# A change to a kernel

A Trainium2 kernel in raw Bass. Each change is traced through the code before it is run; then its result is given, and at the end why.

## The inputs

The reference program's inputs, by name, type and shape:

~~~text
x: float32 [16, 256, 256]
ctx_1024: float32 [16, 256, 256]
mask_BxS2_if1: int32 [16, 256]
L0_attn_w_qkv: float32 [768, 256]
L0_attn_w_proj: float32 [256, 256]
L0_attn_q_norm_w: float32 [16]
L0_attn_k_norm_w: float32 [16]
L0_xattn_Wq: float32 [256, 256]
L0_xattn_Wk: float32 [256, 256]
L0_xattn_Wv: float32 [256, 256]
L0_xattn_Wo: float32 [256, 256]
L0_ffn_routing_token: float32 [256]
L0_ffn_gamma_l: float32 [256]
L0_ffn_w1_l: float32 [128, 256]
L0_ffn_b1_l: float32 [128]
L0_ffn_w2_l: float32 [256, 128]
L0_ffn_b2_l: float32 [256]
L0_ffn_gamma_h: float32 [256]
L0_ffn_w1_h: float32 [1024, 256]
L0_ffn_b1_h: float32 [1024]
L0_ffn_w2_h: float32 [256, 1024]
L0_ffn_b2_h: float32 [256]
~~~

## The kernel

This version passes the check below. Parts that the changes do not touch are left out, as marked.

~~~python
from contextlib import ExitStack
import numpy as np
import concourse.bass as bass
from concourse import mybir
B, T, D, H = 16, 256, 256, 16
HD = D // H
P = 128
TT = T // P
C = D // P
HC = P // HD
TERMS_Q = (0, 0, 0, 1, 1, 2)
TERMS_K = (0, 1, 2, 0, 1, 0)
# ... lines 13 to 18 left out
HG = 4
NG = H // HG
NB = T // VW
PG = NG // C
# ... lines 23 to 26 left out
def build(nc, io):
# ... lines 28 to 31 left out
    with ctx:
        def sb(name, shape, dt=f32):
            return ctx.enter_context(nc.sbuf_tensor(name, shape, dt))
        def sem(name):
            return ctx.enter_context(nc.semaphore(name))
# ... lines 37 to 52 left out
        maski = sb("maski", [B, T], i32); maskf = sb("maskf", [B, T]); maskb = sb("maskb", [B, T], bf16)
        xT = sb("xT", [P, C, T]); xTp = [sb(f"xT{part}", [P, C, T], f32r) for part in ("high", "low")]
        ctxT = sb("ctxT", [P, C, T]); ctxp = [sb(f"ctx{part}", [P, C, T], f32r) for part in ("high", "low")]
        x1T = sb("x1T", [P, C, T])
        xnh = sb("xnh", [P, C, T], f32r); xnl = sb("xnl", [P, C, T], f32r)
        x0 = sb("x0", [P, TT, D]); x1c = sb("x1c", [P, TT, D])
        y = [None, sb("y1", [P, TT, D]), sb("y2", [P, TT, D]), sb("y3", [P, TT, D])]
        st = [None] + [sb(f"st{a}", [P, TT, 6]) for a in (1, 2, 3)]
        mv = [None] + [sb(f"mv{a}", [P, TT, 2]) for a in (1, 2, 3)]
        rstd = [None] + [sb(f"rstd{a}", [P, TT]) for a in (1, 2, 3)]
        ve = [None] + [sb(f"ve{a}", [P, TT]) for a in (1, 2, 3)]
        nmean3 = sb("nmean3", [P, TT])
        xo = [None, sb("x1", [P, TT, D]), sb("x2", [P, TT, D]), sb("x3", [P, TT, D])]
        sq = sb("sq", [P, TT, 2 * D]); ss = sb("ss", [P, TT, 2 * H]); rr = sb("rr", [P, TT, 2 * H]); ms = sb("ms", [P, TT, 2 * H]); nt = sb("nt", [P, TT, 2 * H])
        qn = sb("qn", [P, TT, 2 * D]); rot = sq; qc = sb("qc", [P, TT, 2 * D]); qr = sb("qr", [P, TT, 2 * D])
        xn = sb("xn", [P, TT, D])
        part2 = sb("part2", [P, TT]); ss2 = sb("ss2", [P, TT])
        x2b = sb("x2b", [P, TT, D]); rr2 = sb("rr2", [P, TT]); ssm = sb("ssm", [P, TT])
        warm = sb("warm", [P, 1])
        minus_half = sb("minus_half", [P, TT])
        nat = [None] + [[sb(f"nat{a}{s}", [P, 3, C * T], bf16) for s in "qk"] for a in (1, 2)]
        rest = sb("rest", [P, C * T])
        stk = [None] + [[sb(f"stk{a}{s}", [K_ALL, H, T], bf16) for s in "qk"] for a in (1, 2)]
        va1 = [sb(f"va1{n}", [P, TT, H, VW]) for n in "ab"]; va2 = sb("va2", [P, TT, H, VW])
        mx3 = sb("mx3", [P, H, 3])
        mx2 = sb("mx2", [P, TT, H])
        nm = [None] + [sb(f"nm{a}", [P, TT, H]) for a in (1, 2)]
        nr = [None] + [sb(f"nr{a}", [P, TT, H]) for a in (1, 2)]
# ... lines 81 to 87 stand in the diff
        g = sb("g", [P, FCH, T])
        b2 = y[3]
        staged = pr[:, :, :].rearrange("p h t -> p (h t)")
        wqk1raw = staged[:, 0:2 * C * D].rearrange("p (c n) -> p c n", c=C)
        wv1raw = staged[:, 2 * C * D:3 * C * D].rearrange("p (c n) -> p c n", c=C)
        wk2raw, wv2raw = [staged[:, n * C * D:(n + 1) * C * D].rearrange("p (c n) -> p c n", c=C) for n in (3, 4)]
        w1raw = g[:, :, :].rearrange("p j t -> p (j t)").rearrange("p (c n) -> p c n", c=C)
        kb = nc.dram_tensor("kb", [B, T], bf16)
        bank = [ctx.enter_context(nc.psum_tensor(f"bank{i}", [P, 512], f32)) for i in range(8)]
        bankb = [bk[:, :].bitcast(bf16) for bk in bank]
        OT_BANK, FFN_BANK = 3, 4
        QK1_BANK, V_BANK = (4, 7), (None, 5, 7)
        X1T_BANK, XNT_BANK = 6, 7
        MAX_BANK = (None, 3, 7)
        PROJ_BANK = (None, 6, 7)
        SPLIT_BANK = (None, (5, 6), (6, 5))
        HIDDEN_BANK = (4, 3)
        def two(name):
            return [None, sem(name + "1"), sem(name + "2")]
        s_xhigh = sem("xT_high_ready"); s_xlow = sem("xT_low_ready"); s_whalf = sem("self_weights_halved"); s_chalf = sem("cross_weights_halved"); s_chigh = sem("ctx_high_ready"); s_clow = sem("ctx_low_ready")
        s_wqk1 = sem("wqk1_loaded"); s_wself = sem("self_weights_loaded"); s_wcross = sem("cross_weights_loaded"); s_wffn = sem("ffn_weights_loaded")
        s_const = sem("consts_ready"); s_mask = sem("keybias_step"); s_rows = sem("fixed_rows_ready")
        s_table = sem("rope_table_step"); s_scaled = sem("ffn_weights_scaled"); s_halved = sem("w1_high_ready"); s_w1 = sem("w1_halves_ready"); s_xnhigh = sem("xn_high_ready")
        s_kb = sem("keybias_stored"); s_pool = sem("pool_step")
        s_xT = sem("xT_loaded"); s_ctxT = sem("ctxT_loaded"); s_x0 = sem("x0_loaded")
        s_qk1 = sem("qk1_ready"); s_sq = sem("squares_ready"); s_ss = sem("dve_ss");
        s_qn = sem("qn_ready"); s_rot = sem("pool_rot"); s_rope = sem("rope_ready")
        s_v = two("v_ready"); s_va = two("va_ready")
        s_nat = two("nat_ready"); s_hi = two("hi_ready"); s_rest = two("dve_rest"); s_mid = two("dve_mid")
        s_split = two("split_ready"); s_stk = two("stack_loaded")
# ... lines 118 to 124 stand in the diff
        s_bn = [None] + [sem(f"dve_bn{a}") for a in (1, 2, 3)]
        s_mv = [None] + [sem(f"dve_mv{a}") for a in (1, 2, 3)]
        s_rs = [None] + [sem(f"dve_rs{a}") for a in (1, 2, 3)]
        s_ve = [None] + [sem(f"var{a}_ready") for a in (1, 2, 3)]
        s_x = [None] + [sem(f"x{a}_ready") for a in (1, 2, 3)]
        s_nm3 = sem("negated_mean3_ready"); s_x1t = sem("x1T_ready"); s_x1T = sem("x1T_copied")
        s_p2 = sem("dve_part2"); s_ss2 = sem("dve_ss2"); s_sc2 = sem("scale2_ready"); s_ssm = sem("ssm_ready"); s_xn = sem("xn_ready")
        s_xnt = sem("xnT_ready"); s_xnT = sem("xnT_low_ready"); s_x2b = sem("x2b_ready"); s_x1c = sem("x1c_ready"); s_new = sem("dve_newton")
        s_h = sem("hidden_ready"); s_g = sem("gelu_ready"); s_out = sem("out_stored"); s_warm = sem("exp_table_loaded")
        def wait(eng, s, value):
            if isinstance(value, int) and value <= 0:
                return
            eng.wait_ge(s, value)
        def wait_apart(eng, *waits):
            for s, value in waits:
                wait(eng, s, value)
        def tokens(dram, b):
            return dram[bass.ds(b, 1)].rearrange("o (t p) d -> p (o t) d", p=P)
        def dims(dram, b):
            return dram[bass.ds(b, 1)].rearrange("o (c p) t -> p (o c) t", p=P)
        def first(b):
            return isinstance(b, int) and b == 0
        def starting(b):
            return b == 0
        def live(b):
            return not isinstance(b, int) or 0 <= b < B
# ... lines 151 to 153 left out
        turns = [turn for i in range(B + 1) for turn in (("S", 1, i), ("S", 2, i - 1), ("T", 1, i), ("T", 2, i - 1))
                 if 0 <= turn[2] < B]
        RING = (0, 1, 2)
        def ring_bank(kind, a, b, h):
            return bank[RING[(H * turns.index((kind, a, b)) + h) % len(RING)]]
# ... lines 159 to 198 left out
        def _(sp):
# ... lines 200 to 217 left out
            def stacks(a, b):
                if a == 2 and (first(b) or b == B - 1):
                    sp.wait_ge(s_st[1], H * (b + 1))
                elif a == 2 or b > 1:
                    sp.wait_ge(s_st[a], H * b)
                if a == 2:
                    if first(b):
                        sp.wait_ge(s_rows, 3)
                    load(stack_of(2, b)[1][ROW_BIAS:ROW_BIAS + 1, :, :],
                         kb.ap()[bass.ds(b, 1), :].rearrange("o (h t) -> o h t", h=1).to_broadcast([1, H, T]), s_stk[2])
# ... lines 228 to 230 left out
            def maxima(a, b):
                sp.wait_ge(s_mT[a], b + 1)
                load(stack_of(a, b)[0][ROW_MAX:ROW_MAX + 3, :, :], mT[a][:, :], s_ml[a])
            def step(i):
# ... lines 235 to 240 left out
                if live(s):
                    maxima(1, s)
                if live(c):
                    maxima(2, c)
# ... lines 245 to 258 left out
        def _(pe):
# ... lines 260 to 276 left out
            def four_transposes(k, src):
                for c in range(C):
                    for t in range(TT):
                        last = nc.tensor.transpose(bank[k][:, c * T + t * P:c * T + (t + 1) * P],
                                                   src[:, t, c * P:(c + 1) * P], idf[:, :])
                return last
            def qk1(b, t):
# ... lines 284 to 289 left out
                elif t == 1 and live(b - 3):
                    pe.wait_ge(s_mT[2], b - 2)
                halves_proj(bank[QK1_BANK[t]][:, :], xTp, t, wqk1, 2 if first(b) else 0).then_inc(s_qk1, 1)
            def v1(b):
# ... lines 294 to 297 left out
                elif live(b - 1):
                    pe.wait_ge(s_rest[1], 2 * (b - 1) + 1)
                for t in range(TT):
                    last = halves_proj(bank[V_BANK[1]][:, t * D:(t + 1) * D], xTp, t, wv1)
# ... lines 302 to 305 left out
            def k2(b):
# ... lines 307 to 311 left out
                elif live(b - 1):
                    pe.wait_ge(s_rest[2], 2 * (b - 1) + 1)
                for m in range(C):
                    out = bank[SPLIT_BANK[2][1]][:, m * T:(m + 1) * T]
# ... lines 316 to 319 left out
            def v2(b):
                if live(b - 1):
                    pe.wait_ge(s_y[2], b)
                elif live(b + 2):
                    pe.wait_ge(s_qn, TT * (b + 3))
                for t in range(TT):
                    last = halves_proj(bank[V_BANK[2]][:, t * D:(t + 1) * D], ctxp, t, wv2)
                last.then_inc(s_v[2], 1)
            def q2(b):
                pe.wait_ge(s_x1T, b + 1)
                for c in range(C):
                    last = dim_proj(bank[SPLIT_BANK[2][0]][:, c * T:(c + 1) * T], wq2, c * P, x1T)
                last.then_inc(s_nat[2], 1)
            def transpose_xn(b):
                pe.wait_ge(s_xn, TT * (b + 1))
                if live(b + 1):
                    pe.wait_ge(s_mT[2], b + 2)
                four_transposes(XNT_BANK, xn).then_inc(s_xnt, 1)
            def hidden(b, j):
                if j == 0:
                    if first(b):
                        pe.wait_ge(s_w1, 1)
                    pe.wait_ge(s_xnT, b + 1)
                    if live(b + 4):
                        pe.wait_ge(s_qn, TT * (b + 4) + 1)
                    else:
# ... lines 346 to 352 stand in the diff
                    pe.wait_ge(s_g, FCH * b + j - 1)
                out = bank[HIDDEN_BANK[j % 2]][:, 0:T]
                products = [(w, x, c) for w, x in ((w1h, xnh), (w1h, xnl), (w1l, xnh)) for c in range(C)]
                for n, (w, x, c) in enumerate(products):
                    last = mm(out, w[:, c, j * P:(j + 1) * P], x[:, c, :], n == 0, n == len(products) - 1)
                last.then_inc(s_h, 1)
            def transpose_qk1(b):
                pe.wait_ge(s_rope, TT * (b + 1))
                pe.wait_ge(s_va[1], b + 1)
                four_transposes(SPLIT_BANK[1][0], qr[:, :, 0:D]).then_inc(s_nat[1], 1)
                if live(b - 2):
                    pe.wait_ge(s_rest[2], 2 * (b - 1))
                wait(pe, s_rest[1], 2 * b)
                four_transposes(SPLIT_BANK[1][1], qr[:, :, D:2 * D]).then_inc(s_nat[1], 1)
            def scores(a, b, h):
                if h == 0:
                    if a == 1 and b <= 1:
                        pe.wait_ge(s_rows, 3 * (b + 1))
                    pe.wait_ge(s_stk[a], 16 * NSTK[a] * (b + 1))
                wait_ring(pe, "S", a, b, h)
                out = ring_bank("S", a, b, h)
                q, kk = stack_of(a, b)
                on_pe = a in MASKED_ON_PE
                if on_pe:
                    blocks = out[:, 0:3 * P].rearrange("p (k t) -> p k t", k=3)
                    mm(blocks[:, 0:3:2, :], idb[:, :], cmaskb[:, :, :], True, False, True)
                mm(out[:, 0:P], q[0:K_MAX, h, 0:P], kk[0:K_MAX, h, 0:P], not on_pe, not on_pe, True)
                mm(out[:, P:3 * P], q[0:K_MAX, h, P:T], kk[0:K_MAX, h, :], not on_pe, True, True)\
                    .then_inc(s_s[a], 1)
            def transpose_max(a, b):
                pe.wait_ge(s_mp[a], b + 1)
                if a == 2:
                    pe.wait_ge(s_va[2], b + 1)
                else:
# ... lines 387 to 394 stand in the diff
            def scores_t(a, b, h):
                if h == 0:
                    pe.wait_ge(s_ml[a], 16 * (b + 1))
                wait_ring(pe, "T", a, b, h)
                out = ring_bank("T", a, b, h)
                q, kk = stack_of(a, b)
                mm(out[:, 0:T], kk[0:K_ALL, h, 0:P], q[0:K_ALL, h, :], True, True)
                mm(out[:, T:3 * P], kk[0:K_ALL, h, P:T], q[0:K_ALL, h, P:T], True, True).then_inc(s_st[a], 1)
            def values(a, b, gr):
                pe.wait_ge(s_prob[a], H * b + HG * (gr + 1))
                if gr == 0:
                    pe.wait_ge(s_va[a], b + 1)
# ... lines 407 to 417 stand in the diff
                        h = HG * gr + j
                        out = bank[OT_BANK][VW * j:VW * (j + 1), :]
                        if key == 0:
                            mm(out[:, 0:T], v[:, 0, h, :], pr[:, h % (2 * HG), 0:T], True, False, True)
                        else:
                            last = mm(out[:, P:T], v[:, 1, h, :], pr[:, h % (2 * HG), T:3 * P], False, True, True)
                last.then_inc(s_pv[a], 1)
            def out_proj(a, b):
                if first(b):
                    pe.wait_ge(s_wcross, 16 * N_CROSS)
                if a == 1:
                    if live(b + 1):
                        pe.wait_ge(s_rest[1], 2 * (b + 2))
                    else:
                        pe.wait_ge(s_rest[2], 2 * b)
                else:
                    if live(b + 3):
                        pe.wait_ge(s_qn, TT * (b + 4))
                    else:
                        wait(pe, s_xnT, b)
                pe.wait_ge(s_onT[a], C * (b + 1))
                for t in range(TT):
                    last = tok_proj(bank[PROJ_BANK[a]][:, t * D:(t + 1) * D], onT[a], t, (None, wo1, wo2)[a], 0, D)
                last.then_inc(s_o[a], 1)
            def ffn_out(b, t, j):
                if t == 0 and j == 0:
                    pe.wait_ge(s_g, FCH * (b + 1))
                last = mm(bank[FFN_BANK][:, t * D:(t + 1) * D], g[:, j, t * P:(t + 1) * P], w2[:, j, :],
# ... lines 446 to 454 left out
            def step(i):
# ... lines 456 to 461 left out
                if live(f):
                    add(OUT2_AT[0], values, 2, f, NG - 1)
# ... lines 464 to 493 left out
                if live(s):
                    for gr in range(NG - 1):
                        add(HG * gr + VALUES_AFTER, values, 1, s, gr)
                phase((lambda h: scores_t(1, s, h)) if live(s) else None, others)
                others = {}
                if live(s):
                    add(K2_AT, k2, s)
                    add(OUT1_AT[0], values, 1, s, NG - 1)
                if live(i + 2) and not first(i + 1):
                    add(QK1_AT[0], qk1, i + 2, 0)
                if live(i + 2) and not first(i + 1):
                    add(QK1_AT[1], qk1, i + 2, 1)
                if live(s):
                    add(OUT1_AT[1], out_proj, 1, s)
                if live(i + 2):
                    add(V1_AT, v1, i + 2)
                if live(c):
                    for gr in range(NG - 1):
                        add(HG * gr + VALUES_AFTER, values, 2, c, gr)
                phase((lambda h: scores_t(2, c, h)) if live(c) else None, others)
            pe.wait_ge(s_whalf, 1)
            pe.wait_ge(s_const, 1)
            iterations(step)
        @block.scalar
        def _(act):
            def copy(out, in_):
                return nc.scalar.activation(out, in_, ACT.Copy)
            def copy_v(a, b):
                act.wait_ge(s_v[a], b + 1)
                wait(act, s_pv[a], NG * (b - 1) if a == 1 else NG * b)
                copy(values_of(a, b)[:, :, :, 0:HD], bank[V_BANK[a]][:, :].rearrange("p (t h d) -> p t h d", t=TT, h=H))\
# ... lines 525 to 542 stand in the diff
                copy_dims(x1T, X1T_BANK).then_inc(s_x1T, 1)
            def copy_xn(b):
                act.wait_ge(s_xnt, b + 1)
                wait(act, s_h, FCH * b)
                copy_dims(xnh, XNT_BANK).then_inc(s_xnhigh, 1)
            def high_ctx(b):
                act.wait_ge(s_ctxT, 16 * (b + 1))
                wait(act, s_v[2], b)
                copy(ctxp[0][:, :, :], ctxT[:, :, :]).then_inc(s_chigh, 1)
            def high_x(b):
                act.wait_ge(s_xT, 16 * (b + 1))
                wait(act, s_v[1], b)
                copy(xTp[0][:, :, :], xT[:, :, :]).then_inc(s_xhigh, 1)
            def exponential(a, b, h):
                act.wait_ge(s_st[a], H * b + h + 1)
                if h >= 2 * HG:
                    act.wait_ge(s_pv[a], NG * b + h // HG - 1)
                elif a == 1:
                    wait(act, s_pv[2], NG * (b - 1) - 2 + h // HG + 1)
                    wait(act, s_pv[1], NG * b)
                elif live(b + 1):
                    act.wait_ge(s_pv[1], NG * (b + 1) + 3 + h // HG)
                else:
                    act.wait_ge(s_pv[2], NG * (b - 1) + 3 + h // HG)
                nc.scalar.activation(pr[:, h % (2 * HG), :], ring_bank("T", a, b, h)[:, 0:3 * P], ACT.Exp, scale=HD ** -0.5)\
                    .then_inc(s_exp[a], 1)
            def gelu(b, j):
                act.wait_ge(s_h, FCH * b + j + 1)
                if j == 0:
                    if first(b):
                        act.wait_ge(s_wffn, 16 * N_FFN)
                        act.wait_ge(s_w1, 1)
                    wait(act, s_o[3], b)
                nc.scalar.activation(g[:, j, :], bank[HIDDEN_BANK[j % 2]][:, 0:T], ACT.Gelu, bias=b1[:, j:j + 1])\
                    .then_inc(s_g, 1)
            def load_ffn():
                load(w1raw[:, :, 0:LIGHT * P], io["w1h"].rearrange(chunks, p=P), s_wffn)
                load(w1raw[:, :, LIGHT * P:FCH * P], io["w1l"].rearrange(chunks, p=P), s_wffn)
                load(w2[:, 0:LIGHT, :], io["w2h"].rearrange(chunks, p=P), s_wffn)
                load(w2[:, LIGHT, :], io["w2l"], s_wffn)
                load(b1[:, 0:LIGHT], io["b1h"], s_wffn)
                load(b1[:, LIGHT:FCH], io["b1l"], s_wffn)
                load(gam[:, :, :], io["gam"], s_wffn)
# ... lines 586 to 598 stand in the diff
                        gelu(l, j)
                wait(act, s_warm, i + 2)
                nc.scalar.activation(warm[:, :], minus_half[:, 0:1], ACT.Exp).then_inc(s_warm, 1)
                if first(i + 1):
                    high_x(i + 2)
                if live(i + 1):
                    high_part(1, i + 1, 0, 0)
                    high_part(1, i + 1, 1, 1)
                if first(i + 1):
                    stack_keys(i + 1, 0)
                    squares(i + 2, 0)
                    squares(i + 2, 1)
                    stack_keys(i + 1, 1)
                    stack_keys(i + 1, 2)
                if live(c):
                    copy_v(2, c)
                if live(i + 2) and not first(i + 1):
                    high_x(i + 2)
                if live(s):
# ... lines 618 to 642 stand in the diff
                if first(i + 1):
                    act.wait_ge(s_stk[1], 16 * NSTK[1])
                    load_ffn()
            def squares(b, t):
                act.wait_ge(s_qk1, TT * b + t + 1)
                wait(act, s_ss, TT * b)
                wait(act, s_rope, TT * b)
                nc.scalar.activation(sq[:, t, :], bank[QK1_BANK[t]][:, :], ACT.Square).then_inc(s_sq, 1)
            def high_part(a, b, s, nth):
                act.wait_ge(s_nat[a], 2 * b + nth + 1)
                wait(act, s_stk[a], 16 * NSTK[a] * b)
                copy(nat[a][s][:, 0, :], bank[SPLIT_BANK[a][s]][:, :]).then_inc(s_hi[a], 1)
            def load(dst, src, s):
                act.dma_start(dst, src).then_inc(s, 16)
            def stack_keys(b, part):
                act.wait_ge((s_hi, s_mid, s_split)[part][1], 2 * b + 2)
                for r in range(len(TERMS_K)):
                    if TERMS_K[r] == part:
                        load(stack_of(1, b)[1][r * HD:(r + 1) * HD, :, :], nat[1][1][:, part, :], s_stk[1])
            chunks = "(c p) n -> p c n"
            for w, name in ((wk2raw, "wk2"), (wv2raw, "wv2"), (wo1, "wo1"), (wq2, "wq2"), (wo2, "wo2")):
                load(w[:, :, :], io[name].rearrange(chunks, p=P), s_wcross)
            act.wait_ge(s_const, 1)
            iterations(step)
        @block.vector
        def _(dve):
            V = nc.vector
            def take_rest(a, b, s, nth):
# ... lines 671 to 674 left out
                elif a == 1:
                    wait(dve, s_split[2], 2 * (b - 1))
                elif live(b + 1):
# ... lines 678 to 680 left out
                V.tensor_tensor(rest[:, :], bank[SPLIT_BANK[a][s]][:, :], n[:, 0, :], ALU.subtract)\
# ... lines 682 to 692 left out
            def maxima(a, b, between):
                for h in range(H):
                    if h in between:
                        between[h]()
                    scored = ring_bank("S", a, b, h)
                    dve.wait_ge(s_s[a], H * b + h + 1)
                    if a in MASKED_ON_PE:
                        V.tensor_reduce(mx3[:, h, :], scored[:, 0:3 * P].rearrange("p (k t) -> p k t", k=3),
                                        AX.X, ALU.max, negate=True).then_inc(s_mx[a], 1)
                        continue
                    for t, lo, hi in ((0, 0, P), (1, P, 3 * P)):
                        masked = scored[:, lo:hi]
                        last = V.tensor_tensor_reduce(out=masked, in0=masked, in1=cm[:, 2 * P - (hi - lo):2 * P],
                                                      scale=1.0, scalar=-3e38, op0=ALU.add, op1=ALU.max,
                                                      accum_out=mx2[:, t, h:h + 1])
                    last.then_inc(s_mx[a], 1)
            def max_parts(a, b):
                dve.wait_ge(s_mx[a], H * (b + 1))
                if a in MASKED_ON_PE:
                    V.tensor_copy(nm[a][:, 0, :], mx3[:, :, 0])
                    V.tensor_tensor(nm[a][:, 1, :], mx3[:, :, 1], mx3[:, :, 2], ALU.min).then_inc(s_nm[a], 1)
                else:
                    V.tensor_scalar(nm[a][:, :, :], mx2[:, :, :], -1.0, None, ALU.mult).then_inc(s_nm[a], 1)
                dve.wait_ge(s_nm[a], 4 * b + 1)
                wait(dve, s_mt[a], b)
                V.tensor_copy(mp[a][:, :, 0, :], nm[a][:, :, :]).then_inc(s_nm[a], 1)
                dve.wait_ge(s_nm[a], 4 * b + 2)
                V.tensor_tensor(nr[a][:, :, :], nm[a][:, :, :], mp[a][:, :, 0, :], ALU.subtract).then_inc(s_nm[a], 1)
                dve.wait_ge(s_nm[a], 4 * b + 3)
                V.tensor_copy(mp[a][:, :, 1, :], nr[a][:, :, :]).then_inc(s_nm[a], 1)
                dve.wait_ge(s_nm[a], 4 * b + 4)
                V.tensor_tensor(mp[a][:, :, 2, :], nr[a][:, :, :], mp[a][:, :, 1, :], ALU.subtract).then_inc(s_mp[a], 1)
            def max_t(a, b):
# ... lines 726 to 735 stand in the diff
                elif a == 1 and live(b - 1):
                    dve.wait_ge(s_on[1], n - C)
                    dve.wait_ge(s_onT[1], n - C)
                elif a == 2 and live(b + 1):
                    dve.wait_ge(s_on[1], n + C)
                    dve.wait_ge(s_onT[1], n + C)
# ... lines 742 to 750 stand in the diff
                V.tensor_tensor(on[:, pair, :].rearrange("p (k g d) -> p g k d", g=PG, d=HD), o[:, :, :, 0:HD],
                                rden[a][:, groups, :].rearrange("p g (k o) -> p g k o", o=1)
                                .to_broadcast([P, PG, NB, HD]), ALU.mult).then_inc(s_on[a], 1)
                dve.wait_ge(s_on[a], n)
                wait(dve, s_o[a], b)
                V.transpose(onT[a][:, pair, :], on[:, pair, :]).then_inc(s_onT[a], 1)
            def add_residual(a, b, k, resid):
                dve.wait_ge(s_o[a], b + 1)
                wait(dve, s_x[a], TT * b)
                V.tensor_tensor(y[a][:, :, :], bank[k][:, :].rearrange("p (t d) -> p t d", t=TT), resid[:, :, :], ALU.add)\
                    .then_inc(s_y[a], 1)
            def statistics(a, b):
                dve.wait_ge(s_y[a], b + 1)
                for t in range(TT):
                    V.bn_stats(st[a][:, t, :], y[a][:, t, :]).then_inc(s_bn[a], 1)
                wait(dve, s_rs[a], b)
                if a == 2:
                    wait(dve, s_p2, b)
                for t in range(TT):
                    dve.wait_ge(s_bn[a], TT * b + t + 1)
                    V.bn_aggr(mv[a][:, t, :], st[a][:, t, :]).then_inc(s_mv[a], 1)
            def layer_norm(a, b):
                dve.wait_ge(s_rs[a], b + 1)
                if a == 1:
                    wait(dve, s_x1t, b)
                    wait(dve, s_x1c, b)
                elif a == 2:
# ... lines 778 to 813 left out
            def scale_qk(b, t):
                dve.wait_ge(s_new, NEWTON * (b + 1))
                wait(dve, s_rope, TT * b)
                V.tensor_tensor(qn[:, t, :].rearrange("p (h d) -> p h d", d=HD),
                                bank[QK1_BANK[t]][:, :].rearrange("p (h d) -> p h d", d=HD),
                                rr[:, t, :].rearrange("p (h o) -> p h o", o=1).to_broadcast([P, 2 * H, HD]),
                                ALU.mult).then_inc(s_qn, 1)
            def scale_w1():
                dve.wait_ge(s_wffn, 16 * N_FFN)
                for c in range(C):
                    for which, lo, hi in ((0, 0, LIGHT * P), (1, LIGHT * P, FCH * P)):
                        w = w1raw[:, c, lo:hi]
                        V.tensor_scalar(w, w, gam[:, which, c:c + 1], None, ALU.mult)\
                            .then_inc(s_scaled, 1)
                V.tensor_tensor(b2sum[:, :], b2[:, 0, :], b2[:, 1, :], ALU.add).then_inc(s_scaled, 1)
                dve.wait_ge(s_scaled, N_SCALED)
                V.tensor_copy(w1h[:, :, :], w1raw).then_inc(s_halved, 1)
                dve.wait_ge(s_halved, 1)
                V.tensor_tensor(w1l[:, :, :], w1raw, w1h[:, :, :].bitcast(f32), ALU.subtract).then_inc(s_w1, 1)
            def low_xn(b):
                dve.wait_ge(s_xnhigh, b + 1)
                wait(dve, s_h, FCH * b)
                V.tensor_tensor(xnl[:, :, :], bank[XNT_BANK][:, :].rearrange("p (c t) -> p c t", c=C),
                                xnh[:, :, :].bitcast(f32), ALU.subtract).then_inc(s_xnT, 1)
            def step(i):
                s, c, f, l = i, i - 1, i - 2, i - 3
                def scaled(t):
                    if live(i + 1) and not first(i):
# ... lines 842 to 859 stand in the diff
                def residual_cross():
                    if live(f):
                        dve.wait_ge(s_x1c, f + 1)
                        add_residual(2, f, PROJ_BANK[2], x1c)
                def max_rows():
                    if live(s):
                        max_t(1, s)
                def statistics_cross():
                    if live(f):
                        statistics(2, f)
                if live(c):
                    maxima(2, c, {RESID2_AT: residual_cross, MAXT_AT: max_rows, STAT2_AT: statistics_cross})
                    max_parts(2, c)
                else:
                    residual_cross()
                    max_rows()
                    statistics_cross()
                if live(f):
                    layer_norm(2, f)
                if live(c):
# ... lines 880 to 889 stand in the diff
                    low_xn(f)
                if live(l):
                    dve.wait_ge(s_x2b, l + 1)
                    add_residual(3, l, FFN_BANK, x2b)
# ... lines 894 to 900 stand in the diff
                    layer_norm(3, l)
                if live(i + 2):
                    roots_qk(i + 2)
                if live(s):
# ... lines 905 to 910 stand in the diff
                    layer_norm(1, s)
                if live(i + 2):
# ... lines 913 to 918 stand in the diff
                    scale_qk(i + 2, 1)
                    halve_cross()
            def halves(raw, parts, count):
                V.tensor_copy(parts[0][:, :, :], raw).then_inc(s_whalf, 1)
                dve.wait_ge(s_whalf, count + 1)
                V.tensor_tensor(parts[1][:, :, :], raw, parts[0][:, :, :].bitcast(f32), ALU.subtract).then_inc(s_whalf, 1)
            def halve_cross():
                dve.wait_ge(s_wcross, 16 * N_CROSS)
                for n, (w, raw) in enumerate(((wk2, wk2raw), (wv2, wv2raw))):
                    V.tensor_copy(w[0][:, :, :], raw).then_inc(s_chalf, 1)
                    dve.wait_ge(s_chalf, 2 * n + 1)
                    V.tensor_tensor(w[1][:, :, :], raw, w[0][:, :, :].bitcast(f32), ALU.subtract).then_inc(s_chalf, 1)
            dve.wait_ge(s_wqk1, 16)
            halves(wqk1raw, wqk1, 0)
            dve.wait_ge(s_kb, 16)
            V.tensor_copy(maskf[:, :], maski[:, :]).then_inc(s_mask, 1)
            dve.wait_ge(s_mask, 1)
            V.tensor_scalar(maskf[:, :], maskf[:, :], 0.0, None, ALU.is_equal).then_inc(s_mask, 1)
            dve.wait_ge(s_mask, 2)
            V.tensor_scalar(maskb[:, :], maskf[:, :], BIG, None, ALU.mult).then_inc(s_mask, 1)
            dve.wait_ge(s_wself, 16 * N_SELF)
            halves(wv1raw, wv1, 2)
            for t in range(TT):
                for s in range(2):
                    for half in range(2):
                        d = slice(half * h2, (half + 1) * h2)
# ... lines 945 to 950 left out
        def _(pool):
# ... lines 952 to 992 left out
            def mask_probs(a, b, between):
                for h in range(H):
# ... lines 995 to 997 left out
                    slot = pr[:, h % (2 * HG), :].rearrange("p (k t) -> p k t", t=P)[:, 0:3:2, :]
# ... lines 999 to 1048 left out
            for m in (idf, idb):
                G.memset(m[:, :], 0.0).then_inc(s_pool, 1)
            G.memset(minus_half[:, :], -0.5)
            G.memset(cmaskb[:, :, :], 0.0)
            G.memset(cmask[:, :, :], 0.0).then_inc(s_pool, 1)
            for v in (*va1, va2):
                G.memset(v[:, :, :, :], 0.0).then_inc(s_pool, 1)
            pool.wait_ge(s_pool, 6)
            for m in (idf, idb):
                G.affine_select(out=m[:, :], in_=m[:, :], compare_op=ALU.not_equal, fill=1.0, base=0,
                                pattern=[[-1, P]], channel_multiplier=1)
            for diag, n in ((cmask[:, 1, :], 1), (cmaskb[:, :, :], 2)):
                G.affine_select(out=diag, in_=diag, compare_op=ALU.is_ge, fill=BIG, base=0,
                                pattern=[[0, 2], [-1, P]][2 - n:], channel_multiplier=1)
            for v in (*va1, va2):
                last = G.memset(v[:, :, :, HD:HD + 1], 1.0)
            last.then_inc(s_const, 1)
            iterations(step)
MASKED_ON_PE = (1, 2)
VALUES_AFTER = 7
X1T_AT, OUT2_AT, Q2_AT = 1, (3, 11), 4
HIDDEN_AT = (6, 6, 8, 8, 11, 11, 14, 14, 16)
QKT_AT, MAX1_AT, V2_AT = 2, 4, 6
FFN0_AT = (3, 5, 7, 8, 9, 10, 11, 12, 13)
MAX2_AT, XNT_AT = 5, 12
# ... lines 1074 to 1081 stand in the diff
N_SELF, N_CROSS, N_FFN = 3, 5, 8
N_SCALED = 2 * C + 1
def kernel(**inputs):
    import numpy as _np
    import concourse.bacc as _bacc
    from concourse import mybir as _mybir
    from concourse.bass_utils import run_bass_kernel_spmd as _run
    a = {k: _np.asarray(v) for k, v in inputs.items()}
    half = HD // 2
    freqs = _np.float32(32.0) ** (-_np.arange(0, HD, 2, dtype=_np.float32) / _np.float32(HD))
    angle = _np.arange(T, dtype=_np.float32)[:, None] * freqs[None, :].astype(_np.float32)
    def by_pairs(w):
        return w.reshape(D, HC, C, HD).transpose(0, 2, 3, 1).reshape(D, D)
    def by_blocks(w):
        return w.reshape(C, PG, HG, HD, D).transpose(0, 2, 1, 3, 4).reshape(D, D)
    arrays = {
        "x": a["x"], "xT": a["x"].transpose(0, 2, 1), "ctxT": a["ctx_1024"].transpose(0, 2, 1),
        "mask": a["mask_BxS2_if1"],
        "wqk1": a["L0_attn_w_qkv"][:2 * D].T, "wv1": a["L0_attn_w_qkv"][2 * D:].T, "wo1": by_blocks(a["L0_attn_w_proj"].T),
        "wq2": by_pairs(a["L0_xattn_Wq"]), "wk2": by_pairs(a["L0_xattn_Wk"]), "wv2": a["L0_xattn_Wv"], "wo2": by_blocks(a["L0_xattn_Wo"]),
        "w1h": a["L0_ffn_w1_h"].T, "w1l": a["L0_ffn_w1_l"].T, "w2h": a["L0_ffn_w2_h"].T, "w2l": a["L0_ffn_w2_l"].T,
        "b1h": a["L0_ffn_b1_h"].reshape(FCH - 1, P).T, "b1l": a["L0_ffn_b1_l"].reshape(1, P).T,
        "gam": _np.stack([a["L0_ffn_gamma_h"].reshape(C, P), a["L0_ffn_gamma_l"].reshape(C, P)]).transpose(2, 0, 1),
        "b2": _np.stack([a["L0_ffn_b2_h"], a["L0_ffn_b2_l"]]),
        "nw": _np.stack([a["L0_attn_q_norm_w"], a["L0_attn_k_norm_w"]]),
# ... lines 1107 to 1114 left out
    io["out"] = nc.dram_tensor("out_x", (B, T, D), _mybir.dt.float32, kind="ExternalOutput").ap()
# ... lines 1116 to 1118 left out
~~~

## The check

Each version is built for the chip and then run in the instruction-level simulator with its race detector on. The run must end, and the outputs must be finite and agree with the reference within bounds. A version can fail by a data race, a semaphore race, a deadlock, NaN or inf, wrong values, a read of memory that it has not written, or a refusal by the build. The simulator fills memory that was never written with NaN and refuses most reads of bytes that still belong to an earlier tile.

## Change 1, to the kernel above

~~~diff
--- before.py
+++ after.py
@@ -81,7 +81,7 @@
         mp = [None] + [sb(f"mp{a}", [P, TT, 3, H], bf16) for a in (1, 2)]
         mT = [None] + [sb(f"mT{a}", [3 * H, T], bf16) for a in (1, 2)]
         pr = sb("pr", [P, 2 * HG, 3 * P])
-        oT = sb("oT", [P, NG, T]); tok = sb("tok", [P, NG, T])
+        tok = sb("tok", [P, NG, T])
         rden = [None] + [sb(f"rden{a}", [P, NG, NB]) for a in (1, 2)]
         on = sb("on", [P, C, T])
         onT = [None] + [sb(f"onT{a}", [P, C, T]) for a in (1, 2)]
@@ -118,7 +118,7 @@
         s_s = two("scores_ready"); s_mx = two("max_ready"); s_nm = two("dve_nm"); s_mp = two("maxparts_ready")
         s_mt = two("maxT_ready"); s_mT = two("maxT_copied"); s_ml = two("max_loaded")
         s_st = two("scoresT_ready"); s_exp = two("exp_ready"); s_prob = two("probs_ready")
-        s_pv = two("out_ready"); s_oT = two("outT_copied"); s_tok = two("outtok_ready")
+        s_pv = two("out_ready"); s_tok = two("outtok_ready")
         s_rd = two("dve_rden"); s_on = two("on_ready"); s_onT = two("onT_ready")
         s_o = [None, sem("proj1_ready"), sem("proj2_ready"), sem("ffn_ready")]
         s_y = [None] + [sem(f"dve_y{a}") for a in (1, 2, 3)]
@@ -346,7 +346,7 @@
                         wait(pe, s_y[3], b)
                 elif j == 1:
                     if live(b + 1):
-                        pe.wait_ge(s_oT[2], NG * (b + 2))
+                        pe.wait_ge(s_tok[2], NG * (b + 2))
                     else:
                         wait(pe, s_g, FCH * b)
                 else:
@@ -387,8 +387,8 @@
                     if live(b - 3):
                         pe.wait_ge(s_g, FCH * (b - 3) + LIGHT)
                     if live(b - 2):
-                        pe.wait_ge(s_oT[2], NG * (b - 1))
-                    wait(pe, s_oT[1], NG * b)
+                        pe.wait_ge(s_tok[2], NG * (b - 1))
+                    wait(pe, s_tok[1], NG * b)
                 for t in range(TT):
                     last = nc.tensor.transpose(bankb[MAX_BANK[a]][0:3 * H, t * P:(t + 1) * P], mp[a][:, t, :, :], idb[:, :])
                 last.then_inc(s_mt[a], 1)
@@ -407,11 +407,11 @@
                     if a == 1:
                         pe.wait_ge(s_mT[1], b + 1)
                     elif live(b + 1):
-                        pe.wait_ge(s_oT[1], NG * (b + 2))
+                        pe.wait_ge(s_tok[1], NG * (b + 2))
                     elif live(b - 2):
                         pe.wait_ge(s_g, FCH * (b - 1))
                 else:
-                    pe.wait_ge(s_oT[a], NG * b + gr)
+                    pe.wait_ge(s_tok[a], NG * b + gr)
                 v = values_of(a, b)
                 for key in range(2):
                     for j in range(HG):
@@ -525,18 +525,6 @@
                     .then_inc(s_va[a], 1)
             def copy_dims(dst, k):
                 return copy(dst[:, :, :], bank[k][:, :].rearrange("p (c t) -> p c t", c=C))
-            def copy_group(a, b, gr):
-                act.wait_ge(s_pv[a], NG * b + gr + 1)
-                pair = gr // PG
-                if a == 1 and live(b - 2):
-                    act.wait_ge(s_tok[2], C * (b - 2) + pair + 1)
-                elif a == 1 and live(b - 1):
-                    act.wait_ge(s_tok[1], C * (b - 1) + pair + 1)
-                elif a == 2 and live(b + 1):
-                    act.wait_ge(s_tok[1], C * (b + 1) + pair + 1)
-                elif a == 2:
-                    act.wait_ge(s_tok[2], C * (b - 1) + pair + 1)
-                copy(oT[:, gr, :], bank[OT_BANK][:, 0:T]).then_inc(s_oT[a], 1)
             def copy_x1(b):
                 act.wait_ge(s_x1t, b + 1)
                 wait(act, s_nat[2], 2 * b)
@@ -586,13 +574,8 @@
                 load(b2[:, :, :], io["b2"].rearrange("(o s) d -> o s d", o=1).to_broadcast([P, 2, D]), s_wffn)
             def step(i):
                 s, c, f, l = i, i - 1, i - 2, i - 3
-                if live(f):
-                    copy_group(2, f, NG - 2)
                 if live(c):
                     copy_x1(c)
-                if live(f):
-                    copy_group(2, f, NG - 1)
-                if live(c):
                     high_part(2, c, 0, 1)
                 for j in range(FCH):
                     if live(l):
@@ -618,25 +601,17 @@
                     high_ctx(s)
                 for h in range(H):
                     if live(s):
-                        if h % HG == 0 and h >= 2 * HG:
-                            copy_group(1, s, h // HG - 2)
                         exponential(1, s, h)
                     if h == COPY_XN_AT and live(f):
                         copy_xn(f)
                 for h in range(H):
                     if live(s):
-                        if h == COPY1_AT[0]:
-                            copy_group(1, s, NG - 2)
-                        if h == COPY1_AT[1]:
+                        if h == HIGH2_AT:
                             high_part(2, s, 1, 0)
-                        if h == COPY1_AT[2]:
-                            copy_group(1, s, NG - 1)
                     for t in range(TT):
                         if h == SQ_AT[t] and live(i + 2) and not first(i + 1):
                             squares(i + 2, t)
                     if live(c):
-                        if h % HG == 0 and h >= 2 * HG:
-                            copy_group(2, c, h // HG - 2)
                         exponential(2, c, h)
                     if h == COPY_V1_AT and live(i + 2):
                         copy_v(1, i + 2)
@@ -726,10 +701,9 @@
                 dve.wait_ge(s_mt[a], b + 1)
                 wait(dve, s_ml[a], 16 * b)
                 V.tensor_copy(mT[a][:, :], bankb[MAX_BANK[a]][0:3 * H, 0:T]).then_inc(s_mT[a], 1)
-            def normalise_pair(a, b, pair):
-                n = C * b + pair + 1
-                groups = slice(PG * pair, PG * (pair + 1))
-                dve.wait_ge(s_oT[a], NG * b + PG * (pair + 1))
+            def blocks(a, b, gr):
+                n = C * b + gr // PG + 1
+                dve.wait_ge(s_pv[a], NG * b + gr + 1)
                 if a == 1 and live(b - 2):
                     dve.wait_ge(s_on[2], n - 2 * C)
                     dve.wait_ge(s_onT[2], n - 2 * C)
@@ -742,9 +716,11 @@
                 elif a == 2:
                     dve.wait_ge(s_on[2], n - C)
                     dve.wait_ge(s_onT[2], n - C)
-                V.transpose(tok[:, groups, :].rearrange("p g t -> p (g t)"),
-                            oT[:, groups, :].rearrange("p g t -> p (g t)")).then_inc(s_tok[a], 1)
-                dve.wait_ge(s_tok[a], n)
+                V.transpose(tok[:, gr, :], bank[OT_BANK][:, 0:T]).then_inc(s_tok[a], 1)
+            def normalise_pair(a, b, pair):
+                n = C * b + pair + 1
+                groups = slice(PG * pair, PG * (pair + 1))
+                dve.wait_ge(s_tok[a], NG * b + PG * (pair + 1))
                 o = tok[:, groups, :].rearrange("p g (k w) -> p g k w", w=VW)
                 V.reciprocal(rden[a][:, groups, :], o[:, :, :, HD]).then_inc(s_rd[a], 1)
                 dve.wait_ge(s_rd[a], n)
@@ -842,18 +818,23 @@
                         scale_qk(i + 1, t)
                 def normalise_cross():
                     if live(f):
+                        blocks(2, f, 3)
                         normalise_pair(2, f, 1)
+                def blocks_cross():
+                    if live(f):
+                        blocks(2, f, 2)
                 def split_cross_q():
                     if live(c):
                         split(2, c, 0, 1)
                 if live(s):
-                    maxima(1, s, {QN_AT[0]: lambda: scaled(0), QN_AT[1]: lambda: scaled(1),
+                    maxima(1, s, {BLOCKS2_AT: blocks_cross, QN_AT[0]: lambda: scaled(0), QN_AT[1]: lambda: scaled(1),
                                   NORM2_AT: normalise_cross, SPLITQ_AT: split_cross_q})
                     max_parts(1, s)
                 else:
                     scaled(0)
                     scaled(1)
                     split_cross_q()
+                    blocks_cross()
                     normalise_cross()
                 if starting(i + 1):
                     rotate(dve, V, i + 1)
@@ -880,10 +861,14 @@
                     max_t(2, c)
                 if live(i + 1):
                     split(1, i + 1, 0, 0)
+                if live(s):
+                    blocks(1, s, 0)
                 if live(f):
                     scale2(f)
                 if live(i + 1):
                     split(1, i + 1, 1, 1)
+                if live(s):
+                    blocks(1, s, 1)
                 if first(i):
                     scale_w1()
                 if live(f):
@@ -894,7 +879,9 @@
                     statistics(3, l)
                 if live(s):
                     normalise_pair(1, s, 0)
+                    blocks(1, s, 2)
                     take_rest(2, s, 1, 0)
+                    blocks(1, s, 3)
                     normalise_pair(1, s, 1)
                     split_rest(2, s, 1, 0)
                 if l == B - 1:
@@ -905,6 +892,8 @@
                     dve.wait_ge(s_x0, 16 * (s + 1))
                     add_residual(1, s, PROJ_BANK[1], x0)
                     statistics(1, s)
+                if live(c):
+                    blocks(2, c, 0)
                 if live(i + 2):
                     newton(i + 2, 0)
                 if live(s):
@@ -913,6 +902,7 @@
                     newton(i + 2, 1)
                     newton(i + 2, 2)
                 if live(c):
+                    blocks(2, c, 1)
                     normalise_pair(2, c, 0)
                 if first(i + 1):
                     scale_qk(i + 2, 0)
@@ -1074,8 +1064,8 @@
 FFN1_AT = (0, 1, 2, 3, 4, 6, 8, 9, 10)
 K2_AT, OUT1_AT, QK1_AT, V1_AT = 1, (3, 9), (3, 9), 13
 COPY_XN_AT, COPY_V1_AT = 13, 15
-COPY1_AT, SQ_AT = (0, 3, 3), (5, 10)
-QN_AT, NORM2_AT, SPLITQ_AT, RESID2_AT, MAXT_AT, STAT2_AT = (1, 2), 5, 6, 1, 3, 6
+HIGH2_AT, SQ_AT = 3, (5, 10)
+BLOCKS2_AT, QN_AT, NORM2_AT, SPLITQ_AT, RESID2_AT, MAXT_AT, STAT2_AT = 0, (1, 2), 5, 6, 1, 3, 6
 RSTD3_AT, RSTD1_AT = 3, 13
 NSTK = (None, 2 * len(TERMS_Q), 2 * len(TERMS_Q) + 1)
 NEWTON = 3 + 3 * 3
~~~

### Trace

1. Hunks in order.
 - Buffers: `oT` is deleted; `tok` [P, NG, T] stays.
 - Semaphores: `s_oT` is deleted; `s_tok` will count groups.
 - `hidden` j == 1 waits on `s_tok[2]` for bank 3.
 - `transpose_max(1)` waits on `s_tok[2]` and `s_tok[1]` for bank 3.
 - `values` waits on `s_tok[1]` for gr 0 of attention 2, and on `s_tok[a] >= NG * b + gr` for gr > 0.
 - ACT: `copy_group` and its calls are removed at the step start, in both exponential loops and around `high_part(2, s, 1, 0)`.
 - DVE: new `blocks(a, b, gr)` transposes bank 3 into `tok[:, gr, :]`; `normalise_pair` waits `NG * b + PG * (pair + 1)`.
 - DVE step: `blocks_cross` is added (slot 0 of `maxima(1, s)`, or the else branch), and `blocks` calls appear at eight other places.
 - Constants: `HIGH2_AT = 3`, `BLOCKS2_AT = 0`.

2. Operand and layout of the new transpose. The source is `bank[OT_BANK][:, 0:T]`, fp32 [128, 256] in PSUM; the destination is SBUF fp32 [128, 256]. VectorE may read PSUM, and there is one PSUM input. The Trainium skill's VectorE page describes the transpose as independent 32x32 blocks. The old call flattened two groups of 256 columns, and 256 is a multiple of 32, so splitting by group leaves the same bytes in `tok`. All 128 partitions are written by the four j blocks, given VW = 32 (`VW` itself is on an omitted line, but four blocks over P agree with it). Nothing is wrong here.

3. Counts. NG = 4, C = 2, PG = 2. Each batch gives four `s_tok[a]` increments in the order gr 0, 1, 2, 3. Pair 0 of batch 0 waits 2, pair 1 waits 4; for batch 15 they wait 62 and 64. `hidden(0)` j == 1 waits 8, which is all of attention 2 for batches 0 and 1. Counts agree.

4. Could `tok` be overwritten while being read? Slot 0 in a middle step i is written by `blocks(1, s, 0)`, read by `normalise_pair(1, s, 0)`, then written by `blocks(2, c, 0)`. That write waits `s_on[1] >= n + C` = C(c+1)+1, the completion of the reader. The next step's `blocks(1, s+1, 0)` waits `s_on[2] >= n - 2 * C`, the reader of (2, c, 0). Slot 2 follows (2, f, 2), (1, s, 2) with `s_on[2] >= C(s-2)+2`. For b = 15 of attention 2, `n - C` names batch 14, the last user. The `s_onT` waits moved along and still precede the write of `on`. Every reuse has its wait.

5. Bank 3 reuse. `transpose_max(1, b)` waits for (2, b-2) and (1, b-1), then `values(1, b, 0)` waits `s_mT[1]`. `values(2, b, 0)` waits for all of (1, b+1); for b = 15 it waits `s_g >= 126`, and `hidden(13)` itself waited for (2, 14). PE therefore does not overwrite a bank that DVE still reads.

6. Removed ACT waits. `exponential` has its own `s_pv` waits for `pr` (`h >= 2 * HG` and both early branches), and `copy_v` has its own. Nothing in the printed ACT code used `copy_group` for cover.

7. DVE now releases PE between groups. Is there a cycle in a middle step, say i = 5? T1 phase: `values(1, 5, 1)` at slot 11 needs `blocks(1, 5, 0)`, which needs slot 7. `values(1, 5, 2)` at slot 15 needs `blocks(1, 5, 1)`, which needs slot 11, with `scale2` and a split between. T2 phase: `values(1, 5, 3)` at slot 3 needs `blocks(1, 5, 2)`, before `take_rest(2, 5, 1, 0)`. `blocks(2, 4, 0)` stands behind `roots_qk(7)`, needing squares at ACT slot 10, and behind `out_proj(1, 5)` at slot 9; PE first blocks on it at slot 11. `exponential(2, 4, 12)` needs group 1's product, which needs `blocks(2, 4, 0)` but no later `blocks` call. No cycle shows in the printed lines.

8. Middle step, start of the next S1 phase, i = 6, f = 4. PE at `OUT2_AT[0]` = 3 runs `values(2, 4, 3)`, waiting `s_tok[2] >= 19`. DVE runs `blocks_cross` = `blocks(2, 4, 2)` at slot 0 of `maxima(1, 6)`, needing the product from slot 15 of the previous step. `split_cross_q` comes at slot 6. The order works there because slot 0 precedes slot 6.

9. The else branch, first trips. With s not live at negative i, f and c are not live, so both functions do nothing.

10. The else branch at the tail, i = 16: s = 16 is dead, c = 15, f = 14. DVE order is `scaled(0)`, `scaled(1)`, `split_cross_q()`, `blocks_cross()`, `normalise_cross()`. The scaled calls are dead, since batch 17 does not exist. `split_cross_q` is `split(2, 15, 0, 1)`: the remainder subtraction reads bank `SPLIT_BANK[2][0]` = 6 and `nat[2][0]` part 0. That part is written by ACT `high_part(2, 15, 0, 1)`, which waits `s_nat[2] >= 2 * 15 + 1 + 1` = 32. Increment 31 is `k2(15)` in step 15; increment 32 is `q2(15)`.

11. When does PE issue `q2(15)`? It waits `s_x1T >= 16`, from `copy_x1(c)` in ACT step 16, so it belongs to step 16, at `Q2_AT` = 4. Before it, at slot 3, stands `values(2, 14, 3)` (`add(OUT2_AT[0], values, 2, f, NG - 1)`), whose wait is `s_tok[2] >= 4 * 14 + 3` = 59. The `add` of `q2` and the body of `phase` are omitted; the constants 3 and 4 place it later.

12. Where is `s_tok[2]` then? Step 15 ran `blocks(2, 14, 0)` and `blocks(2, 14, 1)`: 56 + 2 = 58. Increment 59 is `blocks(2, 14, 2)`, issued only by `blocks_cross` in step 16, behind `split_cross_q`.

13. So PE waits for 59; DVE stands in `split(2, 15, 0, 1)`, waiting for ACT's high part; ACT waits for `s_nat[2]` = 32; PE has not reached `q2(15)`. That closes a ring PE → DVE → ACT → PE. In the old code the 59th release came from ACT's `copy_group(2, f, NG - 2)` at the start of its step, ahead of `high_part`, so the same DVE order was harmless.

14. The last trip, i = 17: c is dead, so `split_cross_q` does nothing, and `blocks(2, 15, 2)` would run. Only i = 16 meets the ring.

15. Weighing. Races and layout close. The stop in step 16 depends on no timing; its only unseen support is that PE's slot 4 follows slot 3 when no scores run, and the omitted wait of `split` on the high part. The forecast is a hang near the end of the run, with no earlier fault found.

Verdict before the run: it deadlocks (chance of passing: 6 in 100).

### Result

The version deadlocked.

~~~text
DeadlockException: Deadlock detected!
simulate(): machine quiescent with 42 timeline(s) still parked — deadlock:
  core 0 I-11352: parked on SemWait { wait: SyncWait { sync_type: semaphore, id: 134, ant_name: Some("nat_ready2"), wait_mode: sem_ge_imm, wait_value: Some(32), wait_reg: None }, receive_overhead_ns: 4 }
  core 0 I-15649: parked on SemWait { wait: SyncWait { sync_type: semaphore, id: 136, ant_name: Some("hi_ready2"), wait_mode: sem_ge_imm, wait_value: Some(32), wait_reg: None }, receive_overhead_ns: 11 }
  core 0 I-17841: parked on SemWait { wait: SyncWait { sync_type: semaphore, id: 179, ant_name: Some("dve_y2"), wait_mode: sem_ge_imm, wait_value: Some(15), wait_reg: None }, receive_overhead_ns: 35 }
  core 0 I-8412: parked on SemWait { wait: SyncWait { sync_type: semaphore, id: 168, ant_name: Some("outtok_ready2"), wait_mode: sem_ge_imm, wait_value: Some(59), wait_reg: None }, receive_overhead_ns: 29 }
[cut]
~~~

## Trying a fix

Steps 10 to 13 found this fault. The message shows its four stations: PE parked on `outtok_ready2` 59, ACT on `nat_ready2` 32, DVE on `hi_ready2` 32, and a waiter for `dve_y2` 15. In the else branch `blocks_cross()` must stand before `split_cross_q()`, as in the live branch.

~~~diff
--- before.py
+++ after.py
@@ -834,6 +834,6 @@
                     scaled(0)
                     scaled(1)
+                    blocks_cross()
                     split_cross_q()
-                    blocks_cross()
                     normalise_cross()
                 if starting(i + 1):
~~~

In step 16 `blocks(2, 14, 2)` now needs only the product of group 2 from step 15, so `s_tok[2]` reaches 59, PE passes `values(2, 14, 3)` and reaches `q2(15)`. `blocks(2, 14, 3)` still follows the split, whose inputs no longer depend on it. Counts and space stay the same. The risk left is a PE wait for 60 placed before `q2`, or a race that the stop hid at the tail. Chance of passing: 85 in 100.

The patched version passed the check.

The run confirms that `blocks_cross()` ahead of the split ends the deadlock; it was not run on a chip. This cures the fault and gives up nothing of the change. "its four stations": the ring has three; the `dve_y2` waiter is outside. The message prints semaphores and values but no engines: those come from the code, and the wait inside `split` is on a left-out line. "needs only the product": `blocks` also waits for `s_on[1]` and `s_onT[1]` at 32, reached in step 15. "no longer depend on it": the split's inputs never depended on `blocks(2, 14, 3)`.

## Why change 1 failed

An in-order queue must not hold a release behind a wait that needs, directly or through other engines, work which the engine awaiting the release issues only after that release. The order comes from the `else` branch; slot 0 of `maxima(1, s)` has it right. Before the change, ACT freed the bank with `copy_group(2, f, NG - 2)` ahead of `high_part`.
A chip would hang too (not run): the code's waits cannot be met, and the Trainium skill's page on debugging hangs names unsatisfiable semaphore waits as a cause.

The trace in hindsight. Steps 10 to 13 decided it; their count of 58 is their own, which the message does not print.
Step 1 is false: "`blocks` calls appear at eight other places". Besides `blocks(2, f, 2)` there are seven: one in `normalise_cross`, four for attention 1 and two for (2, c).
Step 14 is false: "The last trip, i = 17". With `l` = i - 3 and `if l == B - 1`, the steps run at least to i = 18. Its claim about the ring stands, since c is live and s dead only at 16.
Step 11 rested on left-out lines, the `add` of `q2` and the body of `phase`; step 10 rested on the unseen wait in `split`. The parked waits bear both out, and the patched version, which changes only that order, passed.

To carry over. When the release of a PSUM bank moves from one engine's queue to another's, check what stands ahead of the release in the new queue on every branch, the tail branch with its own call order included, and whether that needs, directly or through a third engine, work which the engine waiting for the bank issues only after that wait.
